# Recommender kernel: longer tail of steps, deferred output rows, five-bank head start for the last tile, table padding by DMA

A Trainium2 kernel in Tile, reviewed for correctness before it was run.

## The reference

~~~python
import numpy as np
import jax
import jax.numpy as jnp
def _softmax(x, axis=-1):
    return jax.nn.softmax(x, axis=axis)
def _gelu(x):
    return jax.nn.gelu(x, approximate=True)
def _silu(x):
    return jax.nn.silu(x)
def _sigmoid(x):
    return jax.nn.sigmoid(x)
def _layernorm(x, axis=-1, eps=1e-5):
    m = jnp.mean(x, axis=axis, keepdims=True)
    v = jnp.var(x, axis=axis, keepdims=True)
    return (x - m) / jnp.sqrt(v + eps)
def _scatter_add(tgt, idx, src, axis=0):
    return tgt.at[idx].add(src)
def _segment_sum(src, seg, n):
    return jax.ops.segment_sum(src, seg, n)
kernel_name = 'mk_rec_standalone_d1_rec_73007f'
def setup_inputs(seed: int = 0):
    np.random.seed(seed)
    _w = jnp.asarray
    def _rec_inputs():
        import jax
        import jax.numpy as jnp
        _rk = jax.random.key(seed)
        r_token_idx = jnp.stack([jax.random.randint(jax.random.fold_in(jax.random.fold_in(_rk, 1), 0), (16384,), 2, 50000, jnp.int32), jax.random.randint(jax.random.fold_in(jax.random.fold_in(_rk, 1), 1), (16384,), 10, 49996, jnp.int32), jax.random.randint(jax.random.fold_in(jax.random.fold_in(_rk, 1), 2), (16384,), 0, 49995, jnp.int32), jax.random.randint(jax.random.fold_in(jax.random.fold_in(_rk, 1), 3), (16384,), 2, 49991, jnp.int32), jax.random.randint(jax.random.fold_in(jax.random.fold_in(_rk, 1), 4), (16384,), 0, 49990, jnp.int32), jax.random.randint(jax.random.fold_in(jax.random.fold_in(_rk, 1), 5), (16384,), 6, 49999, jnp.int32), jax.random.randint(jax.random.fold_in(jax.random.fold_in(_rk, 1), 6), (16384,), 4, 50000, jnp.int32), jax.random.randint(jax.random.fold_in(jax.random.fold_in(_rk, 1), 7), (16384,), 1, 49993, jnp.int32), jax.random.randint(jax.random.fold_in(jax.random.fold_in(_rk, 1), 8), (16384,), 2, 49982, jnp.int32), jax.random.randint(jax.random.fold_in(jax.random.fold_in(_rk, 1), 9), (16384,), 0, 49993, jnp.int32), jax.random.randint(jax.random.fold_in(jax.random.fold_in(_rk, 1), 10), (16384,), 1, 49998, jnp.int32), jax.random.randint(jax.random.fold_in(jax.random.fold_in(_rk, 1), 11), (16384,), 4, 49998, jnp.int32), jax.random.randint(jax.random.fold_in(jax.random.fold_in(_rk, 1), 12), (16384,), 2, 49994, jnp.int32), jax.random.randint(jax.random.fold_in(jax.random.fold_in(_rk, 1), 13), (16384,), 7, 49996, jnp.int32), jax.random.randint(jax.random.fold_in(jax.random.fold_in(_rk, 1), 14), (16384,), 10, 49995, jnp.int32), jax.random.randint(jax.random.fold_in(jax.random.fold_in(_rk, 1), 15), (16384,), 1, 49995, jnp.int32), jax.random.randint(jax.random.fold_in(jax.random.fold_in(_rk, 1), 16), (16384,), 12, 49997, jnp.int32), jax.random.randint(jax.random.fold_in(jax.random.fold_in(_rk, 1), 17), (16384,), 19, 49995, jnp.int32), jax.random.randint(jax.random.fold_in(jax.random.fold_in(_rk, 1), 18), (16384,), 13, 49997, jnp.int32), jax.random.randint(jax.random.fold_in(jax.random.fold_in(_rk, 1), 19), (16384,), 5, 49991, jnp.int32), jax.random.randint(jax.random.fold_in(jax.random.fold_in(_rk, 1), 20), (16384,), 8, 49997, jnp.int32), jax.random.randint(jax.random.fold_in(jax.random.fold_in(_rk, 1), 21), (16384,), 8, 49997, jnp.int32), jax.random.randint(jax.random.fold_in(jax.random.fold_in(_rk, 1), 22), (16384,), 6, 49982, jnp.int32), jax.random.randint(jax.random.fold_in(jax.random.fold_in(_rk, 1), 23), (16384,), 2, 49999, jnp.int32), jax.random.randint(jax.random.fold_in(jax.random.fold_in(_rk, 1), 24), (16384,), 3, 49998, jnp.int32), jax.random.randint(jax.random.fold_in(jax.random.fold_in(_rk, 1), 25), (16384,), 4, 49991, jnp.int32), jax.random.randint(jax.random.fold_in(jax.random.fold_in(_rk, 1), 26), (16384,), 5, 50000, jnp.int32), jax.random.randint(jax.random.fold_in(jax.random.fold_in(_rk, 1), 27), (16384,), 3, 50000, jnp.int32), jax.random.randint(jax.random.fold_in(jax.random.fold_in(_rk, 1), 28), (16384,), 12, 49995, jnp.int32), jax.random.randint(jax.random.fold_in(jax.random.fold_in(_rk, 1), 29), (16384,), 8, 49989, jnp.int32), jax.random.randint(jax.random.fold_in(jax.random.fold_in(_rk, 1), 30), (16384,), 8, 50000, jnp.int32), jax.random.randint(jax.random.fold_in(jax.random.fold_in(_rk, 1), 31), (16384,), 0, 50000, jnp.int32)], axis=1)
        r_mh1_idx = jax.random.randint(jax.random.fold_in(_rk, 2), (16384, 20), 0, 1000, jnp.int32)
        r_mh2_idx = jnp.stack([jax.random.randint(jax.random.fold_in(jax.random.fold_in(_rk, 3), 0), (16384,), 0, 5000, jnp.int32), jax.random.randint(jax.random.fold_in(jax.random.fold_in(_rk, 3), 1), (16384,), 1, 5000, jnp.int32), jax.random.randint(jax.random.fold_in(jax.random.fold_in(_rk, 3), 2), (16384,), 0, 5000, jnp.int32), jax.random.randint(jax.random.fold_in(jax.random.fold_in(_rk, 3), 3), (16384,), 0, 5000, jnp.int32), jax.random.randint(jax.random.fold_in(jax.random.fold_in(_rk, 3), 4), (16384,), 1, 5000, jnp.int32), jax.random.randint(jax.random.fold_in(jax.random.fold_in(_rk, 3), 5), (16384,), 0, 4999, jnp.int32), jax.random.randint(jax.random.fold_in(jax.random.fold_in(_rk, 3), 6), (16384,), 0, 5000, jnp.int32), jax.random.randint(jax.random.fold_in(jax.random.fold_in(_rk, 3), 7), (16384,), 0, 5000, jnp.int32), jax.random.randint(jax.random.fold_in(jax.random.fold_in(_rk, 3), 8), (16384,), 0, 5000, jnp.int32), jax.random.randint(jax.random.fold_in(jax.random.fold_in(_rk, 3), 9), (16384,), 0, 5000, jnp.int32), jax.random.randint(jax.random.fold_in(jax.random.fold_in(_rk, 3), 10), (16384,), 0, 5000, jnp.int32), jax.random.randint(jax.random.fold_in(jax.random.fold_in(_rk, 3), 11), (16384,), 0, 5000, jnp.int32), jax.random.randint(jax.random.fold_in(jax.random.fold_in(_rk, 3), 12), (16384,), 0, 5000, jnp.int32), jax.random.randint(jax.random.fold_in(jax.random.fold_in(_rk, 3), 13), (16384,), 0, 4999, jnp.int32), jax.random.randint(jax.random.fold_in(jax.random.fold_in(_rk, 3), 14), (16384,), 0, 5000, jnp.int32), jax.random.randint(jax.random.fold_in(jax.random.fold_in(_rk, 3), 15), (16384,), 0, 5000, jnp.int32), jax.random.randint(jax.random.fold_in(jax.random.fold_in(_rk, 3), 16), (16384,), 0, 4999, jnp.int32), jax.random.randint(jax.random.fold_in(jax.random.fold_in(_rk, 3), 17), (16384,), 0, 5000, jnp.int32), jax.random.randint(jax.random.fold_in(jax.random.fold_in(_rk, 3), 18), (16384,), 0, 5000, jnp.int32), jax.random.randint(jax.random.fold_in(jax.random.fold_in(_rk, 3), 19), (16384,), 0, 4998, jnp.int32)], axis=1)
        r_mh3_idx = jnp.stack([jax.random.randint(jax.random.fold_in(jax.random.fold_in(_rk, 4), 0), (16384,), 4, 10000, jnp.int32), jax.random.randint(jax.random.fold_in(jax.random.fold_in(_rk, 4), 1), (16384,), 1, 10000, jnp.int32), jax.random.randint(jax.random.fold_in(jax.random.fold_in(_rk, 4), 2), (16384,), 2, 10000, jnp.int32), jax.random.randint(jax.random.fold_in(jax.random.fold_in(_rk, 4), 3), (16384,), 0, 9998, jnp.int32), jax.random.randint(jax.random.fold_in(jax.random.fold_in(_rk, 4), 4), (16384,), 0, 10000, jnp.int32), jax.random.randint(jax.random.fold_in(jax.random.fold_in(_rk, 4), 5), (16384,), 0, 9998, jnp.int32), jax.random.randint(jax.random.fold_in(jax.random.fold_in(_rk, 4), 6), (16384,), 2, 10000, jnp.int32), jax.random.randint(jax.random.fold_in(jax.random.fold_in(_rk, 4), 7), (16384,), 5, 10000, jnp.int32), jax.random.randint(jax.random.fold_in(jax.random.fold_in(_rk, 4), 8), (16384,), 1, 9999, jnp.int32), jax.random.randint(jax.random.fold_in(jax.random.fold_in(_rk, 4), 9), (16384,), 0, 10000, jnp.int32), jax.random.randint(jax.random.fold_in(jax.random.fold_in(_rk, 4), 10), (16384,), 0, 10000, jnp.int32), jax.random.randint(jax.random.fold_in(jax.random.fold_in(_rk, 4), 11), (16384,), 0, 9995, jnp.int32), jax.random.randint(jax.random.fold_in(jax.random.fold_in(_rk, 4), 12), (16384,), 0, 9998, jnp.int32), jax.random.randint(jax.random.fold_in(jax.random.fold_in(_rk, 4), 13), (16384,), 1, 9999, jnp.int32), jax.random.randint(jax.random.fold_in(jax.random.fold_in(_rk, 4), 14), (16384,), 0, 10000, jnp.int32), jax.random.randint(jax.random.fold_in(jax.random.fold_in(_rk, 4), 15), (16384,), 0, 10000, jnp.int32), jax.random.randint(jax.random.fold_in(jax.random.fold_in(_rk, 4), 16), (16384,), 0, 10000, jnp.int32), jax.random.randint(jax.random.fold_in(jax.random.fold_in(_rk, 4), 17), (16384,), 0, 10000, jnp.int32), jax.random.randint(jax.random.fold_in(jax.random.fold_in(_rk, 4), 18), (16384,), 0, 10000, jnp.int32), jax.random.randint(jax.random.fold_in(jax.random.fold_in(_rk, 4), 19), (16384,), 2, 9999, jnp.int32)], axis=1)
        r_oh1_idx = jax.random.randint(jax.random.fold_in(_rk, 5), (16384,), 0, 100, jnp.int32)
        r_oh2_idx = jax.random.randint(jax.random.fold_in(_rk, 6), (16384,), 0, 50, jnp.int32)
        r_oh3_idx = jax.random.randint(jax.random.fold_in(_rk, 7), (16384,), 0, 20, jnp.int32)
        r_oh4_idx = jax.random.randint(jax.random.fold_in(_rk, 8), (16384,), 0, 1000, jnp.int32)
        return r_token_idx, r_mh1_idx, r_mh2_idx, r_mh3_idx, r_oh1_idx, r_oh2_idx, r_oh3_idx, r_oh4_idx
    r_token_idx, r_mh1_idx, r_mh2_idx, r_mh3_idx, r_oh1_idx, r_oh2_idx, r_oh3_idx, r_oh4_idx = _rec_inputs()
    def _L0_rec_setup():
        import jax, jax.numpy as jnp
        import numpy as np
        B = 8192
        L_TOK, L_MH = (32, 20)
        EMB = 64
        TOK_V, TOK_D = (50000, 300)
        key = jax.random.key(seed)
        ks = iter(jax.random.split(key, 64))
        def ridx(hi, shape):
            return jax.random.randint(next(ks), shape, 0, hi, dtype=jnp.int32)
        def rn(shape, scale=0.02):
            return jax.random.normal(next(ks), shape, dtype=jnp.float32) * scale
        return {'token_idx': ridx(TOK_V, (B, L_TOK)), 'mh1_idx': ridx(1000, (B, L_MH)), 'mh2_idx': ridx(5000, (B, L_MH)), 'mh3_idx': ridx(10000, (B, L_MH)), 'oh1_idx': ridx(100, (B,)), 'oh2_idx': ridx(50, (B,)), 'oh3_idx': ridx(20, (B,)), 'oh4_idx': ridx(1000, (B,)), 'word_emb': rn((TOK_V, TOK_D), 1.0), 'emb_mh1': rn((1000, EMB)), 'emb_mh2': rn((5000, EMB)), 'emb_mh3': rn((10000, EMB)), 'emb_oh1': rn((100, EMB)), 'emb_oh2': rn((50, EMB)), 'emb_oh3': rn((20, EMB)), 'emb_oh4': rn((1000, EMB)), 'wide_mh1': rn((1000, 1)), 'wide_mh2': rn((5000, 1)), 'wide_mh3': rn((10000, 1)), 'wide_oh1': rn((100, 1)), 'wide_oh2': rn((50, 1)), 'wide_oh3': rn((20, 1)), 'wide_oh4': rn((1000, 1)), 'W1': rn((748, 1024)), 'b1': jnp.zeros((1024,), jnp.float32), 'W2': rn((1024, 512)), 'b2': jnp.zeros((512,), jnp.float32), 'W3': rn((512, 256)), 'b3': jnp.zeros((256,), jnp.float32), 'Wd': rn((256, 1)), 'bd': jnp.zeros((1,), jnp.float32)}
    _L0_rec_all = _L0_rec_setup()
    _L0_rec_in = {k: v for k, v in _L0_rec_all.items() if k in ('word_emb', 'emb_mh1', 'emb_mh2', 'emb_mh3', 'emb_oh1', 'emb_oh2', 'emb_oh3', 'emb_oh4', 'wide_mh1', 'wide_mh2', 'wide_mh3', 'wide_oh1', 'wide_oh2', 'wide_oh3', 'wide_oh4', 'W1', 'b1', 'W2', 'b2', 'W3', 'b3', 'Wd', 'bd', )}
    del _L0_rec_all
    return {
        "r_token_idx": r_token_idx,
        "r_mh1_idx": r_mh1_idx,
        "r_mh2_idx": r_mh2_idx,
        "r_mh3_idx": r_mh3_idx,
        "r_oh1_idx": r_oh1_idx,
        "r_oh2_idx": r_oh2_idx,
        "r_oh3_idx": r_oh3_idx,
        "r_oh4_idx": r_oh4_idx,
        "L0_rec_word_emb": _L0_rec_in["word_emb"],
        "L0_rec_emb_mh1": _L0_rec_in["emb_mh1"],
        "L0_rec_emb_mh2": _L0_rec_in["emb_mh2"],
        "L0_rec_emb_mh3": _L0_rec_in["emb_mh3"],
        "L0_rec_emb_oh1": _L0_rec_in["emb_oh1"],
        "L0_rec_emb_oh2": _L0_rec_in["emb_oh2"],
        "L0_rec_emb_oh3": _L0_rec_in["emb_oh3"],
        "L0_rec_emb_oh4": _L0_rec_in["emb_oh4"],
        "L0_rec_wide_mh1": _L0_rec_in["wide_mh1"],
        "L0_rec_wide_mh2": _L0_rec_in["wide_mh2"],
        "L0_rec_wide_mh3": _L0_rec_in["wide_mh3"],
        "L0_rec_wide_oh1": _L0_rec_in["wide_oh1"],
        "L0_rec_wide_oh2": _L0_rec_in["wide_oh2"],
        "L0_rec_wide_oh3": _L0_rec_in["wide_oh3"],
        "L0_rec_wide_oh4": _L0_rec_in["wide_oh4"],
        "L0_rec_W1": _L0_rec_in["W1"],
        "L0_rec_b1": _L0_rec_in["b1"],
        "L0_rec_W2": _L0_rec_in["W2"],
        "L0_rec_b2": _L0_rec_in["b2"],
        "L0_rec_W3": _L0_rec_in["W3"],
        "L0_rec_b3": _L0_rec_in["b3"],
        "L0_rec_Wd": _L0_rec_in["Wd"],
        "L0_rec_bd": _L0_rec_in["bd"],
    }
def reference(r_token_idx, r_mh1_idx, r_mh2_idx, r_mh3_idx, r_oh1_idx, r_oh2_idx, r_oh3_idx, r_oh4_idx, L0_rec_word_emb, L0_rec_emb_mh1, L0_rec_emb_mh2, L0_rec_emb_mh3, L0_rec_emb_oh1, L0_rec_emb_oh2, L0_rec_emb_oh3, L0_rec_emb_oh4, L0_rec_wide_mh1, L0_rec_wide_mh2, L0_rec_wide_mh3, L0_rec_wide_oh1, L0_rec_wide_oh2, L0_rec_wide_oh3, L0_rec_wide_oh4, L0_rec_W1, L0_rec_b1, L0_rec_W2, L0_rec_b2, L0_rec_W3, L0_rec_b3, L0_rec_Wd, L0_rec_bd):
    import jax
    import jax.numpy as jnp
    def _L0_rec_ref(token_idx, mh1_idx, mh2_idx, mh3_idx, oh1_idx, oh2_idx, oh3_idx, oh4_idx, word_emb, emb_mh1, emb_mh2, emb_mh3, emb_oh1, emb_oh2, emb_oh3, emb_oh4, wide_mh1, wide_mh2, wide_mh3, wide_oh1, wide_oh2, wide_oh3, wide_oh4, W1, b1, W2, b2, W3, b3, Wd, bd):
        import jax, jax.numpy as jnp
        import numpy as np
        B = 8192
        L_TOK, L_MH = (32, 20)
        EMB = 64
        TOK_V, TOK_D = (50000, 300)
        tok = word_emb[token_idx].mean(axis=1)
        e1 = emb_mh1[mh1_idx].mean(axis=1)
        e2 = emb_mh2[mh2_idx].mean(axis=1)
        e3 = emb_mh3[mh3_idx].mean(axis=1)
        o1 = emb_oh1[oh1_idx]
        o2 = emb_oh2[oh2_idx]
        o3 = emb_oh3[oh3_idx]
        o4 = emb_oh4[oh4_idx]
        emb = jnp.concatenate([tok, e1, e2, e3, o1, o2, o3, o4], axis=1)
        wide = (wide_mh1[mh1_idx].sum(axis=(1, 2)) + wide_mh2[mh2_idx].sum(axis=(1, 2)) + wide_mh3[mh3_idx].sum(axis=(1, 2)) + wide_oh1[oh1_idx][:, 0] + wide_oh2[oh2_idx][:, 0] + wide_oh3[oh3_idx][:, 0] + wide_oh4[oh4_idx][:, 0])[:, None]
        h = jax.nn.relu(emb @ W1 + b1)
        h = jax.nn.relu(h @ W2 + b2)
        h = jax.nn.relu(h @ W3 + b3)
        return jax.nn.sigmoid(h @ Wd + bd + wide)
    y = _L0_rec_ref(r_token_idx, r_mh1_idx, r_mh2_idx, r_mh3_idx, r_oh1_idx, r_oh2_idx, r_oh3_idx, r_oh4_idx, L0_rec_word_emb, L0_rec_emb_mh1, L0_rec_emb_mh2, L0_rec_emb_mh3, L0_rec_emb_oh1, L0_rec_emb_oh2, L0_rec_emb_oh3, L0_rec_emb_oh4, L0_rec_wide_mh1, L0_rec_wide_mh2, L0_rec_wide_mh3, L0_rec_wide_oh1, L0_rec_wide_oh2, L0_rec_wide_oh3, L0_rec_wide_oh4, L0_rec_W1, L0_rec_b1, L0_rec_W2, L0_rec_b2, L0_rec_W3, L0_rec_b3, L0_rec_Wd, L0_rec_bd)
    return y
~~~

## The kernel before

This version passed the check below.

~~~python
from contextlib import ExitStack
import concourse.bass as bass
import concourse.tile as tile
from concourse import mybir
from concourse.masks import make_identity
from concourse._compat import with_exitstack
F32 = mybir.dt.float32
BF16 = mybir.dt.bfloat16
FP8 = mybir.dt.float8e3
I32 = mybir.dt.int32
U32 = mybir.dt.uint32
U16 = mybir.dt.uint16
AF = mybir.ActivationFunctionType
ALU = mybir.AluOpType
AX = mybir.AxisListType
P = 128
N_TOK, TOK_D = 32, 300
N_MH, EMB = 20, 64
ROW = EMB + 1
D1, D2, D3 = 1024, 512, 256
TOK_GROUP = 2
TOK_LAG = 3
TOK_BUFS = 7
HOT_BUFS = 3
WAKE = 16
EARLY = 3
BLOCK = 256
LAYER_TILES = 3
LAST_TILES = 2
HALF = P // 2
UPPER = 256.0
COUNT = 64.0
N_SMALL = 3 * N_MH + 4
ONEHOT = 6
SPLIT = 7
PART = 3 * SPLIT
STEPS = -(-HALF // ONEHOT)
TABLE_PACE = 1.5
LAYER_TIME = 2.5
SMALL = ("e1", "o4", "e2", "e3", "o1", "o2", "o3")
WIDE_IN_FRONT = ("mh1", "mh3", "oh2", "oh4")
COLUMN = {f: k * ROW for k, f in enumerate(("e1", "e2", "e3", "o1", "o2", "o3", "o4"))}
TOK_AT = 7 * ROW
WIDE_AT = COLUMN["o4"]
G_COLS = TOK_AT + TOK_D
IDX_MH = N_TOK
IDX_COLS = N_TOK + N_SMALL
@with_exitstack
def tile_rec_kernel(
    ctx: ExitStack,
    tc: tile.TileContext,
    idx: bass.AP,
    word: bass.AP,
    mh1: bass.AP,
    mh2: bass.AP,
    mh3: bass.AP,
    oh1: bass.AP,
    oh2: bass.AP,
    oh3: bass.AP,
    oh4: bass.AP,
    w1: bass.AP,
    b1: bass.AP,
    w2: bass.AP,
    b2: bass.AP,
    w3: bass.AP,
    b3: bass.AP,
    wd: bass.AP,
    bd: bass.AP,
    out: bass.AP,
):
    nc = tc.nc
    B = out.shape[0]
    NSUB, N = BLOCK // P, LAYER_TILES * P
    M1, M2, M3 = D1 // P, D2 // P, D3 // P
    tables = {"e1": mh1, "o4": oh4, "e2": mh2, "e3": mh3, "o1": oh1, "o2": oh2, "o3": oh3}
    slices, n_h = {}, 0
    for f in SMALL:
        n = -(-tables[f].shape[0] // P)
        slices[f] = (n_h, n_h + n)
        n_h += n
    tokp = ctx.enter_context(tc.tile_pool(name="tok", bufs=TOK_BUFS))
    const = ctx.enter_context(tc.tile_pool(name="const", bufs=1))
    idxp = ctx.enter_context(tc.tile_pool(name="idx", bufs=3))
    keyp = ctx.enter_context(tc.tile_pool(name="keys", bufs=1))
    scp = ctx.enter_context(tc.tile_pool(name="sc", bufs=2))
    ohp = ctx.enter_context(tc.tile_pool(name="onehot", bufs=HOT_BUFS))
    cp = ctx.enter_context(tc.tile_pool(name="counts", bufs=2))
    gp = ctx.enter_context(tc.tile_pool(name="g", bufs=2))
    wp = ctx.enter_context(tc.tile_pool(name="wide", bufs=2))
    xp = ctx.enter_context(tc.tile_pool(name="x", bufs=2))
    hp = ctx.enter_context(tc.tile_pool(name="h", bufs=1))
    ps_h = ctx.enter_context(tc.tile_pool(name="ps_h", bufs=2, space=bass.MemoryType.PSUM))
    ps_c = ctx.enter_context(tc.tile_pool(name="ps_c", bufs=2, space=bass.MemoryType.PSUM))
    ps_g = ctx.enter_context(tc.tile_pool(name="ps_g", bufs=1, space=bass.MemoryType.PSUM))
    ps_v = ctx.enter_context(tc.tile_pool(name="ps_v", bufs=1, space=bass.MemoryType.PSUM))
    chunk_rows = [
        [(0, 300, 428)],
        [(0, 428, 556)],
        [(0, 556, 684)],
        [(1, 684, 748), (1 + EMB, 0, TOK_D - 2 * P)],
        [(0, TOK_D - 2 * P, TOK_D - P)],
        [(0, TOK_D - P, TOK_D)],
    ]
    chunk_k = [max(at + b - a for at, a, b in rows) for rows in chunk_rows]
    chunk_at = [1, 1 + 2 * ROW, 1 + 4 * ROW, WIDE_AT, G_COLS - 2 * P, G_COLS - P]
    NK = len(chunk_rows)
    N_EARLY = 3
    ident = const.tile([P, P], F32, name="ident")
    make_identity(nc, ident)
    ident_bf = const.tile([P, P], BF16, name="ident_bf")
    nc.vector.tensor_copy(ident_bf, ident)
    scale = const.tile([P, NK], F32, name="scale")
    nc.vector.memset(scale, 1.0)
    nc.vector.memset(scale[:, 0:1], 1.0 / N_MH)
    nc.vector.memset(scale[0:EMB, 1:2], 1.0 / N_MH)
    nc.vector.memset(scale[:, 4:6], 1.0 / N_TOK)
    nc.vector.tensor_reduce(scale[:, 3:4], ident[:, 0 : 1 + EMB], AX.X, ALU.add)
    nc.vector.tensor_scalar(
        scale[:, 3:4], scale[:, 3:4], 1.0 - 1.0 / N_TOK, 1.0 / N_TOK, op0=ALU.mult, op1=ALU.add
    )
    own = ps_v.tile([P, 512], F32, name="own")
    tok_sum = own[:, 128 : 128 + TOK_D]
    iota_i = keyp.tile([P, n_h], I32, name="iota_i", tag="low")
    nc.gpsimd.iota(iota_i, pattern=[[1, n_h]], base=0, channel_multiplier=0)
    iota_s = keyp.tile([P, n_h], BF16, name="iota_s", tag="keys")
    nc.vector.tensor_copy(iota_s, iota_i)
    nc.vector.tensor_copy(own[:, 0 : n_h // 2], iota_s.bitcast(F32))
    iota = own[:, 0 : n_h // 2].bitcast(BF16)
    first = const.tile([P, 2, N_SMALL], I32, name="first")
    lookups = [("e1", N_MH), ("e2", N_MH), ("e3", N_MH), ("o1", 1), ("o2", 1), ("o3", 1), ("o4", 1)]
    at = 0
    for f, n in lookups:
        nc.vector.memset(first[:, :, at : at + n], slices[f][0])
        at += n
    terms = const.tile([P, n_h, 3 * ROW], BF16, name="terms")
    minus_count = const.tile([P, P], BF16, name="minus_count")
    nc.vector.tensor_single_scalar(minus_count, ident, -1.0 / COUNT, op=ALU.mult)
    def load_tables(part0, tag):
        raw = hp.tile([P, PART, ROW], F32, name="raw", tag=tag)
        for f in SMALL:
            table, (h0, h1) = tables[f], slices[f]
            full, rest = divmod(table.shape[0], P)
            a, b = max(h0, part0), min(h0 + full, part0 + PART)
            if a < b:
                nc.sync.dma_start(
                    out=raw[:, a - part0 : b - part0, :],
                    in_=table[(a - h0) * P : (b - h0) * P, :].rearrange("(h p) d -> p h d", p=P),
                )
            if rest and part0 <= h0 + full < part0 + PART:
                nc.vector.memset(raw[:, h0 + full - part0, :], 0.0)
                nc.sync.dma_start(out=raw[0:rest, h0 + full - part0, :], in_=table[full * P :, :])
        return raw
    def convert_tables():
        tags = ("even", "odd")
        parts = range(0, n_h, PART)
        raws = [load_tables(parts[k], tags[k]) for k in range(2)]
        yield
        pieces = []
        for k, part0 in enumerate(parts):
            for at in range(part0, min(part0 + PART, n_h), SPLIT):
                pieces.append((k, at, min(at + SPLIT, part0 + PART, n_h)))
        def term(p, c):
            _, a, b = pieces[p]
            return terms[:, a:b, c * ROW : (c + 1) * ROW]
        def rows(p):
            k, a, b = pieces[p]
            return raws[k][:, a - parts[k] : b - parts[k], :]
        def make(p, c):
            if c == 0:
                nc.scalar.activation(term(p, 0), rows(p), AF.Copy, scale=COUNT)
                return
            _, a, b = pieces[p]
            left = ps_h.tile([P, SPLIT, ROW], F32, name="left", tag="ph")[:, 0 : b - a, :]
            nc.tensor.matmul(left, ident, rows(p), start=True, stop=False)
            for k in range(c):
                nc.tensor.matmul(left, minus_count, term(p, k), start=False, stop=(k == c - 1))
            nc.scalar.activation(term(p, c), left, AF.Copy, scale=COUNT)
        for step in range(len(pieces) + 2):
            for c in (2, 1, 0):
                if 0 <= step - c < len(pieces):
                    make(step - c, c)
            k, _, b = pieces[min(max(step - 2, 0), len(pieces) - 1)]
            if step >= 2 and b in parts and k + 2 < len(parts):
                raws.append(load_tables(parts[k + 2], tags[k % 2]))
            yield 1
    w1_sb = const.tile([P, NK, D1], F32, name="w1_sb")
    w2_sb = const.tile([P, M1, D2], F32, name="w2_sb")
    w3_sb = const.tile([P, M2, D3], F32, name="w3_sb")
    wd_sb = const.tile([P, M3], F32, name="wd_sb")
    b1_sb = const.tile([P, M1], F32, name="b1_sb")
    b2_sb = const.tile([P, M2], F32, name="b2_sb")
    b3_sb = const.tile([P, M3], F32, name="b3_sb")
    bd_sb = const.tile([1, 1], F32, name="bd_sb")
    def load_weights():
        nc.vector.memset(w1_sb[0:1, 3, :], 0.0)
        for k, rows in enumerate(chunk_rows):
            for at, a, b in rows:
                nc.sync.dma_start(out=w1_sb[at : at + b - a, k, :], in_=w1[a:b, :])
        nc.sync.dma_start(out=w2_sb, in_=w2.rearrange("(k p) m -> p k m", p=P))
        nc.sync.dma_start(out=w3_sb, in_=w3.rearrange("(k p) m -> p k m", p=P))
        for sb, dram in ((wd_sb, wd), (b1_sb, b1), (b2_sb, b2), (b3_sb, b3), (bd_sb, bd)):
            nc.sync.dma_start(out=sb, in_=dram)
    g_of = {}
    def features(t):
        if t not in g_of:
            g_of[t] = gp.tile([P, G_COLS], F32, name="g")
        return g_of[t]
    n_groups = N_TOK // TOK_GROUP
    n_all = B // P * n_groups + TOK_LAG
    summed = set()
    token_indices = {}
    def add_up(t, q, rows):
        a, b = rows[:, 0:TOK_D], rows[:, TOK_D : 2 * TOK_D]
        if q == 0:
            nc.vector.tensor_add(tok_sum, a, b)
        else:
            nc.vector.tensor_add(tok_sum, tok_sum, a)
            to = tok_sum
            if q == n_groups - 1:
                to = features(t)[:, TOK_AT:G_COLS]
                summed.add(t)
            nc.vector.tensor_add(to, tok_sum, b)
    def tokens():
        under_way = []
        for n in range(n_all):
            if n < n_all - TOK_LAG:
                t, q = divmod(n, n_groups)
                it = token_indices[t // NSUB][:, t % NSUB, :].bitcast(U32)
                rows = tokp.tile([P, TOK_GROUP * TOK_D], F32, name="tok_rows")
                for r in range(TOK_GROUP):
                    j = q * TOK_GROUP + r
                    nc.gpsimd.indirect_dma_start(
                        out=rows[:, r * TOK_D : (r + 1) * TOK_D],
                        out_offset=None,
                        in_=word,
                        in_offset=bass.IndirectOffsetOnAxis(ap=it[:, j : j + 1], axis=0),
                    )
                under_way.append((t, q, rows))
            if n >= TOK_LAG:
                add_up(*under_way.pop(0))
            yield 1
    def load_indices(blk):
        b0 = blk * BLOCK
        it = idxp.tile([P, NSUB, N_TOK], I32, name="it")
        nc.sync.dma_start(
            out=it, in_=idx[b0 : b0 + BLOCK, 0:N_TOK].rearrange("(s p) c -> p s c", p=P)
        )
        ix = keyp.tile([P, 2, N_SMALL], I32, name="ix")
        for s in range(NSUB):
            nc.sync.dma_start(
                out=ix[s * HALF : (s + 1) * HALF],
                in_=idx[b0 + s * P : b0 + (s + 1) * P, IDX_MH:IDX_COLS].rearrange(
                    "(p f) c -> p f c", f=2
                ),
            )
        token_indices[blk] = it
        return ix
    def lookup_keys(ix):
        low = keyp.tile([P, 2, N_SMALL], I32, name="low", tag="low")
        nc.vector.tensor_single_scalar(low, ix, P - 1, op=ALU.bitwise_and)
        nc.vector.tensor_single_scalar(ix, ix, 7, op=ALU.logical_shift_right)
        keys = keyp.tile([P, 2, 2 * N_SMALL], BF16, name="keys", tag="keys")
        view = keys.rearrange("p w (f c) -> p w f c", f=2)
        nc.vector.tensor_copy(view[:, 0], low)
        nc.vector.tensor_add(view[:, 1], ix, first)
        return keys
    def key_columns(keys):
        two = ps_c.tile([P, 2, 512], F32, name="pc")
        pk = two[:, 0, 0:P].bitcast(BF16).rearrange("p (w c) -> p w c", w=2)
        for w in range(2):
            nc.tensor.transpose(pk[:, w, :], keys[:, w, :], ident_bf)
        sc = scp.tile([P, P, 2, 2], BF16, name="sc")
        def evict():
            nc.vector.tensor_copy(
                sc.rearrange("p c w d -> p w c d"), pk.unsqueeze(3).to_broadcast([P, 2, P, 2])
            )
        return sc, evict
    def one_hots(sc, s, i):
        b = i * ONEHOT
        rows = min(ONEHOT, HALF - b)
        hot = ohp.tile([P, 2 * ONEHOT, n_h], BF16, name="hot")
        shape = [P, 2 * rows, n_h // 2, 2]
        at = s * HALF + b
        nc.vector.tensor_tensor(
            hot[:, 0 : 2 * rows, :].rearrange("p i (n d) -> p i n d", d=2),
            iota.rearrange("p (n d) -> p n d", d=2).unsqueeze(1).to_broadcast(shape),
            sc[:, at : at + rows].rearrange("p b w d -> p (b w) d").unsqueeze(2).to_broadcast(shape),
            ALU.is_equal,
        )
        upper = hot.rearrange("p (k w) n -> p k w n", w=2)[HALF:P, 0:rows, 0, 0:P]
        nc.scalar.activation(upper, upper, AF.Copy, scale=UPPER)
        return hot
    def counts(cnt, hot, i):
        b = i * ONEHOT
        rows = min(ONEHOT, HALF - b)
        n = rows // 2
        pc = ps_c.tile([P, 2, 512], F32, name="pc")
        for k in range(rows):
            at = k % n * n_h
            nc.tensor.matmul(
                pc[:, k // n, at : at + n_h], hot[:, 2 * k, 0:P], hot[:, 2 * k + 1, :], start=True, stop=True
            )
        nc.scalar.activation(
            cnt[:, :, b : b + rows].rearrange("l h (g k) -> l h g k", g=2),
            pc[:, :, 0 : n * n_h].rearrange("l g (k h) -> l h g k", h=n_h),
            AF.Copy,
        )
    def field_columns(g, pair):
        a, b = COLUMN[pair[0]], COLUMN[pair[-1]]
        by_field = g[:, 0:TOK_AT].rearrange("p (f d) -> p f d", d=ROW)
        return by_field[:, a // ROW : b // ROW + 1 : max((b - a) // ROW, 1)]
    def small_sums(t, cnt):
        by_slice = cnt.bitcast(FP8)
        for i in (0, 2, 4, 6):
            pair = SMALL[i : i + 2]
            n = len(pair)
            pg = ps_g.tile([P, 2, 3 * ROW], F32, name="pg")
            def evict(pair=pair, n=n, pg=pg):
                nc.vector.tensor_reduce(
                    field_columns(features(t), pair),
                    pg[:, 0:n, :].rearrange("p f (c d) -> p f d c", c=3),
                    AX.X,
                    ALU.add,
                )
            for j, f in enumerate(pair):
                h0, h1 = slices[f]
                for h in range(h0, h1):
                    nc.tensor.matmul(
                        pg[:, j, :], by_slice[:, h, :], terms[:, h, :], start=(h == h0), stop=(h == h1 - 1)
                    )
                    yield evict if f == pair[-1] and h == h1 - 1 else None
    def wide_term(g):
        wide = wp.tile([P, 1], F32, name="wide")
        nc.vector.tensor_reduce(
            wide,
            g[:, 2 * ROW - 1 : 8 * ROW - 1].rearrange("p (c d) -> p c d", d=2 * ROW)[:, :, 0:2],
            AX.XY,
            ALU.add,
        )
        nc.vector.tensor_add(g[:, WIDE_AT : WIDE_AT + 1], wide, g[:, 0:1])
    class Block:
        def __init__(self, first, n):
            self.first, self.n, self.missing = first, n * P, NK * n
            self.x = xp.tile([P, NK, N], F32, name="x")
        def transpose(self, t, ks):
            at = (t - self.first) * P
            g = features(t)
            n = 3
            banks = len(ks) // n
            if banks > 1:
                two = ps_c.tile([P, 2, 512], F32, name="pc")
            else:
                two = ps_h.tile([P, 1, n * P], F32, name="pt", tag="ph")
            pt = two[:, :, 0 : n * P].rearrange("p a (c b) -> p a c b", c=n)
            for j, k in enumerate(ks):
                c = chunk_at[k]
                nc.tensor.transpose(pt[:, j // n, j % n, :], g[:, c : c + P], ident)
            self.missing -= len(ks)
            def evict():
                nc.vector.tensor_tensor(
                    self.x[:, ks[0] : ks[-1] + 1, at : at + P].rearrange("p (a c) b -> p a c b", a=banks),
                    pt,
                    scale[:, ks[0] : ks[-1] + 1]
                    .rearrange("p (a c) -> p a c", a=banks)
                    .unsqueeze(3)
                    .to_broadcast([P, banks, n, P]),
                    ALU.mult,
                )
            return evict
        def chunk(self, k):
            return self.x[: chunk_k[k], k, 0 : self.n]
        def wide(self):
            return self.x[0:1, 3, 0 : self.n]
    def early_part(block):
        part = []
        for pair in range(2):
            two = ps_c.tile([P, 2, 512], F32, name="pc")
            for m in range(2):
                part.append(two[:, m, :])
                for k in range(N_EARLY):
                    nc.tensor.matmul(
                        part[-1][:, 0 : block.n],
                        w1_sb[: chunk_k[k], k, (2 * pair + m) * P : (2 * pair + m + 1) * P],
                        block.chunk(k),
                        start=(k == 0),
                        stop=False,
                    )
        return part
    pending = []
    def flush_outputs():
        while pending:
            pending.pop(0)()
    def layer(dst, weights, bias, srcs, n_out, part=None):
        n = srcs[0].shape[-1]
        for m in range(n_out):
            begun = part is not None and m < 4
            ph = part[m] if begun else ps_h.tile([P, N], F32, name="ph", tag="ph")
            for k, src in enumerate(srcs):
                if begun and k < N_EARLY:
                    continue
                if k == len(srcs) - 1:
                    flush_outputs()
                nc.tensor.matmul(
                    ph[:, 0:n],
                    weights[: src.shape[0], k, m * P : (m + 1) * P],
                    src,
                    start=(k == 0),
                    stop=(k == len(srcs) - 1),
                )
                if k < len(srcs) - 1:
                    yield 1
            def evict(m=m, ph=ph):
                nc.scalar.activation(dst[:, m, 0:n], ph[:, 0:n], AF.Relu, bias=bias[:, m : m + 1])
            pending.append(evict)
            yield 1
    def mlp(block, part=None):
        n = block.n
        h1 = hp.tile([P, M1, N], F32, name="h1", tag="odd")
        yield from layer(h1, w1_sb, b1_sb, [block.chunk(k) for k in range(NK)], M1, part)
        h2 = hp.tile([P, M2, N], F32, name="h2", tag="even")
        yield from layer(h2, w2_sb, b2_sb, [h1[:, k, 0:n] for k in range(M1)], M2)
        flush_outputs()
        h3 = hp.tile([P, M3 + 1, N], F32, name="h3", tag="odd")
        yield from layer(h3, w3_sb, b3_sb, [h2[:, k, 0:n] for k in range(M2)], M3)
        po = ps_h.tile([1, N], F32, name="po", tag="ph")
        for k in range(M3):
            if k == M3 - 1:
                flush_outputs()
            nc.tensor.matmul(
                po[:, 0:n], wd_sb[:, k : k + 1], h3[:, k, 0:n], start=(k == 0), stop=(k == M3 - 1)
            )
            yield 1
        y = h3[0:1, M3, 0:n]
        nc.vector.tensor_add(y, po[:, 0:n], block.wide())
        nc.scalar.activation(y, y, AF.Sigmoid, bias=bd_sb)
        b0 = block.first * P
        nc.sync.dma_start(out=out[b0 : b0 + n, :].rearrange("n o -> o n"), in_=y)
    class Paced:
        def __init__(self, gen, size=1):
            self.gen, self.size, self.done = gen, size, 0
        def to(self, size):
            while self.done < size:
                work = next(self.gen, self)
                if work is self:
                    return
                self.done += (work or 0) * self.size
        def finish(self):
            for _ in self.gen:
                pass
    n_of = {f: slices[f][1] - slices[f][0] for f in SMALL}
    sizes_of_pairs = [sum(n_of[f] for f in SMALL[i : i + 2]) for i in (0, 2, 4, 6)]
    large = -(-sizes_of_pairs[1] // 6)
    early_sums = {1: sizes_of_pairs[0], 9: sizes_of_pairs[2], **{i: large for i in range(3, 8)}}
    late_sums = {2: large, 10: sizes_of_pairs[3]}
    sums_done = [0]
    for i in range(STEPS):
        sums_done.append(min(sums_done[-1] + early_sums.get(i, 0) + late_sums.get(i, 0), n_h))
    later = []
    def run_sums(gen, n, step, due):
        for _ in range(n):
            evict = next(gen, None)
            if evict:
                later.append((due, evict))
    def flush(step):
        for entry in [e for e in later if e[0] <= step]:
            later.remove(entry)
            entry[1]()
    tiles = B // P
    n_steps = tiles * STEPS + WAKE
    mlp_work = NK * M1 + M1 * M2 + M2 * M3 + M3
    sizes = [LAYER_TILES] * ((tiles - LAST_TILES) // LAYER_TILES) + [1] * LAST_TILES
    ends = [n for k, size in enumerate(sizes) for n in [sum(sizes[: k + 1])] * size]
    block_of = {}
    def ready(t):
        return max(-(-(n_groups * (t + 1) + TOK_LAG) * n_steps // n_all) + 1, (t + 2) * STEPS + 2)
    def block_for(t):
        if t not in block_of:
            n = ends[t] - t
            block = Block(t, n)
            block_of.update({t + k: block for k in range(n)})
        return block_of[t]
    ctx.enter_context(tc.manual_schedule())
    ix = load_indices(0)
    toks = Paced(tokens())
    tables_on_chip = convert_tables()
    next(tables_on_chip)
    tables_on_chip = Paced(tables_on_chip)
    sc, evict = key_columns(lookup_keys(ix))
    evict()
    hot = one_hots(sc, 0, 0)
    layers, cnt, sums, waiting = None, None, None, []
    for step in range(n_steps):
        t, i = divmod(step, STEPS)
        s = t % NSUB
        blk = t // NSUB + 1
        more = blk * NSUB < tiles
        if i == 0:
            sums = small_sums(t - 1, cnt) if 1 <= t <= tiles else None
            if t < tiles:
                if s == 0 and t:
                    sc = next_sc
                cnt = cp.tile([P, n_h, HALF], U16, name="cnt", tag="counts")
        if t < tiles:
            hot_now = hot
            if more and s == 0 and i == 0:
                ix = load_indices(blk)
            if more and s == 0 and i == 8:
                next_keys = lookup_keys(ix)
            if i < STEPS - 1:
                hot = one_hots(sc, s, i + 1)
            elif t + 1 < tiles:
                hot = one_hots(next_sc if s == NSUB - 1 else sc, (s + 1) % NSUB, 0)
            flush_outputs()
            counts(cnt, hot_now, i)
            tables_on_chip.to(TABLE_PACE * (step - 2))
            if t == 1 and i == STEPS - 1:
                load_weights()
        else:
            flush_outputs()
        if sums:
            run_sums(sums, early_sums.get(i, 0), step, step)
        if waiting and step >= waiting[0][0]:
            _, k, ks = waiting[0]
            if k in summed or ks[0] < N_EARLY and k == tiles - 1:
                waiting.pop(0)
                block = block_for(k)
                later.append((step, block.transpose(k, ks)))
                if not block.missing:
                    flush(step)
                    if layers:
                        layers.finish()
                    layers = Paced(mlp(block), LAYER_TIME * block.n / P)
                    last = block.first + block.n // P
                    begin, left = step, min(ready(ends[last] - 1) if last < tiles else n_steps, n_steps - EARLY) - step
        toks.to(n_all * (step + 1) / n_steps)
        if t < tiles and more and s == 1 and i == 5:
            next_sc, evict = key_columns(next_keys)
            later.append((step, evict))
        ahead = 0
        if sums:
            ahead = n_h * (i + 1) / STEPS - sums_done[i + 1]
        if layers:
            layers.to(mlp_work * layers.size * (step + 1 - begin) / left + ahead)
        if sums:
            run_sums(sums, late_sums.get(i, 0), step, step + 1)
        flush(step)
        if i == 0 and 2 <= t <= tiles + 1:
            wide_term(features(t - 2))
            if t - 2 < tiles - 1:
                waiting.append((step + 2, t - 2, range(NK)))
            else:
                waiting.append((step + 1, t - 2, range(N_EARLY)))
                waiting.append((step + 2, t - 2, range(N_EARLY, NK)))
        if step == n_steps - EARLY:
            part = early_part(block_of[tiles - 1])
    layers.finish()
    for _, k, ks in waiting:
        block = block_for(k)
        block.transpose(k, ks)()
    Paced(mlp(block, part)).finish()
def kernel(**inputs):
    import numpy as np
    import concourse.bacc as bacc
    from concourse.bass_utils import run_bass_kernel_spmd
    a = {k: np.asarray(v) for k, v in inputs.items()}
    def w(name):
        return a["L0_rec_" + name]
    batch = a["r_token_idx"].shape[0]
    indices = [a["r_token_idx"], a["r_mh1_idx"], a["r_mh2_idx"], a["r_mh3_idx"]]
    indices += [a[f"r_oh{i}_idx"][:, None] for i in (1, 2, 3, 4)]
    laid = {"idx": np.concatenate(indices, axis=1), "word_emb": w("word_emb")}
    for t in ("mh1", "mh2", "mh3", "oh1", "oh2", "oh3", "oh4"):
        row = [w("emb_" + t), w("wide_" + t)]
        laid[t] = np.concatenate(row[::-1] if t in WIDE_IN_FRONT else row, axis=1)
    for i in (1, 2, 3):
        laid[f"W{i}"] = w(f"W{i}")
        laid[f"b{i}"] = w(f"b{i}").reshape(-1, P).T
    laid["Wd"] = w("Wd").reshape(-1, P).T
    laid["bd"] = w("bd").reshape(1, 1)
    nc = bacc.Bacc("TRN2", target_bir_lowering=False, num_devices=1)
    arrays, args = {}, []
    for name, x in laid.items():
        x = np.ascontiguousarray(x)
        arrays[f"in_{name}_dram"] = x
        args.append(
            nc.dram_tensor(
                f"in_{name}_dram", x.shape, mybir.dt.from_np(x.dtype), kind="ExternalInput"
            ).ap()
        )
    args.append(nc.dram_tensor("out_0_dram", (batch, 1), F32, kind="ExternalOutput").ap())
    with tile.TileContext(nc) as tc:
        tile_rec_kernel(tc, *args)
    r = run_bass_kernel_spmd(nc, [arrays], core_ids=[0])
    return r.results[0]["out_0_dram"]
~~~

## The change

The change lets the token gather trail the small-table sums further, so the loop runs 27 extra steps instead of 16, and the index and feature pools grow by one buffer each to cover that lag. The tail of the MLP is re-paced: a completed block queues until the previous MLP is done, and the last tile's x lives in an idle counts slot. Five output chunks of its first layer, instead of four, are begun before the tokens arrive. The final add, sigmoid and store of each block are deferred so that they do not hold up the engines, and the padding rows of the tables are zeroed by DMA instead of a VectorE memset.

~~~diff
--- before.py
+++ after.py
@@ -19,12 +19,13 @@
 ROW = EMB + 1
 D1, D2, D3 = 1024, 512, 256
 TOK_GROUP = 2
 TOK_LAG = 3
-TOK_BUFS = 7
+TOK_BUFS = 6
 HOT_BUFS = 3
-WAKE = 16
+WAKE = 27
 EARLY = 3
+LAST_LAYERS = 6
 BLOCK = 256
 LAYER_TILES = 3
 LAST_TILES = 2
 HALF = P // 2
@@ -79,14 +80,14 @@
         slices[f] = (n_h, n_h + n)
         n_h += n
     tokp = ctx.enter_context(tc.tile_pool(name="tok", bufs=TOK_BUFS))
     const = ctx.enter_context(tc.tile_pool(name="const", bufs=1))
-    idxp = ctx.enter_context(tc.tile_pool(name="idx", bufs=3))
+    idxp = ctx.enter_context(tc.tile_pool(name="idx", bufs=4))
     keyp = ctx.enter_context(tc.tile_pool(name="keys", bufs=1))
     scp = ctx.enter_context(tc.tile_pool(name="sc", bufs=2))
     ohp = ctx.enter_context(tc.tile_pool(name="onehot", bufs=HOT_BUFS))
     cp = ctx.enter_context(tc.tile_pool(name="counts", bufs=2))
-    gp = ctx.enter_context(tc.tile_pool(name="g", bufs=2))
+    gp = ctx.enter_context(tc.tile_pool(name="g", bufs=3))
     wp = ctx.enter_context(tc.tile_pool(name="wide", bufs=2))
     xp = ctx.enter_context(tc.tile_pool(name="x", bufs=2))
     hp = ctx.enter_context(tc.tile_pool(name="h", bufs=1))
     ps_h = ctx.enter_context(tc.tile_pool(name="ps_h", bufs=2, space=bass.MemoryType.PSUM))
@@ -134,8 +135,10 @@
         at += n
     terms = const.tile([P, n_h, 3 * ROW], BF16, name="terms")
     minus_count = const.tile([P, P], BF16, name="minus_count")
     nc.vector.tensor_single_scalar(minus_count, ident, -1.0 / COUNT, op=ALU.mult)
+    zeros = const.tile([P, ROW], F32, name="zeros")
+    nc.vector.memset(zeros, 0.0)
     def load_tables(part0, tag):
         raw = hp.tile([P, PART, ROW], F32, name="raw", tag=tag)
         for f in SMALL:
             table, (h0, h1) = tables[f], slices[f]
@@ -146,9 +149,9 @@
                     out=raw[:, a - part0 : b - part0, :],
                     in_=table[(a - h0) * P : (b - h0) * P, :].rearrange("(h p) d -> p h d", p=P),
                 )
             if rest and part0 <= h0 + full < part0 + PART:
-                nc.vector.memset(raw[:, h0 + full - part0, :], 0.0)
+                nc.sync.dma_start(out=raw[rest:P, h0 + full - part0, :], in_=zeros[rest:P, :])
                 nc.sync.dma_start(out=raw[0:rest, h0 + full - part0, :], in_=table[full * P :, :])
         return raw
     def convert_tables():
         tags = ("even", "odd")
@@ -340,9 +343,12 @@
         nc.vector.tensor_add(g[:, WIDE_AT : WIDE_AT + 1], wide, g[:, 0:1])
     class Block:
         def __init__(self, first, n):
             self.first, self.n, self.missing = first, n * P, NK * n
-            self.x = xp.tile([P, NK, N], F32, name="x")
+            if first + n < B // P:
+                self.x = xp.tile([P, NK, N], F32, name="x")
+            else:
+                self.x = cp.tile([P, NK, n * P], F32, name="x_last", tag="counts")
         def transpose(self, t, ks):
             at = (t - self.first) * P
             g = features(t)
             n = 3
@@ -374,27 +380,31 @@
     def early_part(block):
         part = []
         for pair in range(2):
             two = ps_c.tile([P, 2, 512], F32, name="pc")
-            for m in range(2):
-                part.append(two[:, m, :])
-                for k in range(N_EARLY):
-                    nc.tensor.matmul(
-                        part[-1][:, 0 : block.n],
-                        w1_sb[: chunk_k[k], k, (2 * pair + m) * P : (2 * pair + m + 1) * P],
-                        block.chunk(k),
-                        start=(k == 0),
-                        stop=False,
-                    )
+            part += [two[:, 0, :], two[:, 1, :]]
+        part.append(ps_g.tile([P, 2, 3 * ROW], F32, name="pg").rearrange("p f d -> p (f d)"))
+        for m, to in enumerate(part):
+            for k in range(N_EARLY):
+                nc.tensor.matmul(
+                    to[:, 0 : block.n],
+                    w1_sb[: chunk_k[k], k, m * P : (m + 1) * P],
+                    block.chunk(k),
+                    start=(k == 0),
+                    stop=False,
+                )
         return part
-    pending = []
+    pending, rows_out = [], []
+    def flush_rows():
+        while rows_out:
+            rows_out.pop(0)()
     def flush_outputs():
         while pending:
             pending.pop(0)()
     def layer(dst, weights, bias, srcs, n_out, part=None):
         n = srcs[0].shape[-1]
         for m in range(n_out):
-            begun = part is not None and m < 4
+            begun = part is not None and m < len(part)
             ph = part[m] if begun else ps_h.tile([P, N], F32, name="ph", tag="ph")
             for k, src in enumerate(srcs):
                 if begun and k < N_EARLY:
                     continue
@@ -414,8 +424,9 @@
             pending.append(evict)
             yield 1
     def mlp(block, part=None):
         n = block.n
+        flush_rows()
         h1 = hp.tile([P, M1, N], F32, name="h1", tag="odd")
         yield from layer(h1, w1_sb, b1_sb, [block.chunk(k) for k in range(NK)], M1, part)
         h2 = hp.tile([P, M2, N], F32, name="h2", tag="even")
         yield from layer(h2, w2_sb, b2_sb, [h1[:, k, 0:n] for k in range(M1)], M2)
@@ -429,13 +440,15 @@
             nc.tensor.matmul(
                 po[:, 0:n], wd_sb[:, k : k + 1], h3[:, k, 0:n], start=(k == 0), stop=(k == M3 - 1)
             )
             yield 1
-        y = h3[0:1, M3, 0:n]
-        nc.vector.tensor_add(y, po[:, 0:n], block.wide())
-        nc.scalar.activation(y, y, AF.Sigmoid, bias=bd_sb)
-        b0 = block.first * P
-        nc.sync.dma_start(out=out[b0 : b0 + n, :].rearrange("n o -> o n"), in_=y)
+        def finish():
+            y = h3[0:1, M3, 0:n]
+            nc.vector.tensor_add(y, po[:, 0:n], block.wide())
+            nc.scalar.activation(y, y, AF.Sigmoid, bias=bd_sb)
+            b0 = block.first * P
+            nc.sync.dma_start(out=out[b0 : b0 + n, :].rearrange("n o -> o n"), in_=y)
+        rows_out.append(finish)
     class Paced:
         def __init__(self, gen, size=1):
             self.gen, self.size, self.done = gen, size, 0
         def to(self, size):
@@ -472,8 +485,14 @@
     ends = [n for k, size in enumerate(sizes) for n in [sum(sizes[: k + 1])] * size]
     block_of = {}
     def ready(t):
         return max(-(-(n_groups * (t + 1) + TOK_LAG) * n_steps // n_all) + 1, (t + 2) * STEPS + 2)
+    def deadline(block):
+        last = block.first + block.n // P
+        ahead = tiles - 1 - last
+        if ahead == 1 and block.n > P:
+            return n_steps - LAST_LAYERS
+        return ready(ends[last] - 1) if ahead > 0 else n_steps
     def block_for(t):
         if t not in block_of:
             n = ends[t] - t
             block = Block(t, n)
@@ -487,9 +506,9 @@
     tables_on_chip = Paced(tables_on_chip)
     sc, evict = key_columns(lookup_keys(ix))
     evict()
     hot = one_hots(sc, 0, 0)
-    layers, cnt, sums, waiting = None, None, None, []
+    layers, cnt, sums, waiting, complete = None, None, None, [], []
     for step in range(n_steps):
         t, i = divmod(step, STEPS)
         s = t % NSUB
         blk = t // NSUB + 1
@@ -518,33 +537,41 @@
         else:
             flush_outputs()
         if sums:
             run_sums(sums, early_sums.get(i, 0), step, step)
+        outputs = list(rows_out)
         if waiting and step >= waiting[0][0]:
             _, k, ks = waiting[0]
             if k in summed or ks[0] < N_EARLY and k == tiles - 1:
                 waiting.pop(0)
                 block = block_for(k)
                 later.append((step, block.transpose(k, ks)))
                 if not block.missing:
-                    flush(step)
-                    if layers:
-                        layers.finish()
-                    layers = Paced(mlp(block), LAYER_TIME * block.n / P)
-                    last = block.first + block.n // P
-                    begin, left = step, min(ready(ends[last] - 1) if last < tiles else n_steps, n_steps - EARLY) - step
+                    complete.append(block)
+        if complete and (layers is None or layers.done >= layers.total or complete[0].first + complete[0].n // P < tiles - 1):
+            flush(step)
+            block = complete.pop(0)
+            if layers:
+                layers.finish()
+            layers = Paced(mlp(block), LAYER_TIME * block.n / P)
+            layers.total = mlp_work * layers.size
+            begin, left = step, max(deadline(block) - step, 1)
         toks.to(n_all * (step + 1) / n_steps)
         if t < tiles and more and s == 1 and i == 5:
             next_sc, evict = key_columns(next_keys)
             later.append((step, evict))
         ahead = 0
         if sums:
             ahead = n_h * (i + 1) / STEPS - sums_done[i + 1]
         if layers:
-            layers.to(mlp_work * layers.size * (step + 1 - begin) / left + ahead)
+            layers.to(mlp_work * layers.size * min((step + 1 - begin) / left, 1) + ahead)
+            if layers.done >= layers.total:
+                layers.finish()
         if sums:
             run_sums(sums, late_sums.get(i, 0), step, step + 1)
         flush(step)
+        if outputs and rows_out[: len(outputs)] == outputs:
+            flush_rows()
         if i == 0 and 2 <= t <= tiles + 1:
             wide_term(features(t - 2))
             if t - 2 < tiles - 1:
                 waiting.append((step + 2, t - 2, range(NK)))
@@ -552,13 +579,16 @@
                 waiting.append((step + 1, t - 2, range(N_EARLY)))
                 waiting.append((step + 2, t - 2, range(N_EARLY, NK)))
         if step == n_steps - EARLY:
             part = early_part(block_of[tiles - 1])
-    layers.finish()
+    while complete or layers:
+        layers.finish()
+        layers = Paced(mlp(complete.pop(0))) if complete else None
     for _, k, ks in waiting:
         block = block_for(k)
         block.transpose(k, ks)()
     Paced(mlp(block, part)).finish()
+    flush_rows()
 def kernel(**inputs):
     import numpy as np
     import concourse.bacc as bacc
     from concourse.bass_utils import run_bass_kernel_spmd
~~~

## The check

The check is the build for the chip, then a run in the instruction-level simulator with its race detector on. The run must end, and the outputs must be finite and agree with the reference within bounds. The ways it can end:

A. it passes
B. a data race: two accesses to the same memory (SBUF, PSUM or DRAM) that nothing orders
C. a semaphore race: a wait that different increments can meet, or an increment or clear that is not ordered with a wait and can change what the wait sees
D. deadlock or hang: instructions wait on each other for ever, whether the build finds the cycle, the simulator stops, or the run times out
E. NaN or inf turns up in an output or on the way
F. wrong values: finite, but they differ from the reference by more than the check allows
G. a read of memory that was never written or still holds another tile's data, or an access out of bounds
H. the build refuses the kernel: no space, an operand or instruction that the hardware rules do not allow, or a check of the builder such as low-precision accumulation
I. the chip stops the program with an error

## The review, before the run

The sizes are `tiles` = 128, `n_h` = 138, `STEPS` = 11, `n_steps` = 1435 and `n_all` = 2051.

**SBUF space.** Per partition, with each tile rounded up to 32 B:
- const 100896, tok 14400, idx 1024, keys 1600, sc 2048, onehot 9984
- counts 35328, g 9120, wide 64, x 18432, h 18432

The total is 211328, and the limit is about 208 KiB. The margin is about 1.5 KiB. `x_last` needs 3072 B in a 17664 B slot. PSUM is 2 + 4 + 1 + 1 = 8 banks, as before.

**Index tiles.** `it` of block b is last read near step 22.39(b+1). With four buffers its slot is rewritten at 22(b+3), which is later for every b up to 63. Three would have failed near the end.

**Feature tiles.** Tile t is summed once `toks` passes item 16t+18: t=124 near step 1400, 125 at 1411, 126 at 1423, 127 at 1434. `g` of 127 takes 124's slot near step 1409, after the transpose of 124. Three buffers suffice.

**x tiles.** Deferring `finish` extends the life of `block.wide()`. `flush_rows()` is the first statement of the next `mlp`, and the loop also flushes leftovers one step later. Block b+2 first writes x about 11 steps after that. Tile 126's x takes the slot of block 120–122. That block's row is flushed at step 1412, where the target 39.7 − 13.3 is positive, and the write comes at 1424.

**x_last.** It takes the slot of `cnt` 126, last read by step 1407. Its first write is at 1425, when the early transpose of 127 follows 126 out of `waiting`. `early_part` reads it at 1432.

**End sequence.**
- Block 123–125 starts at 1412 with deadline 1429; its 90 yields × 7.5 = 675 are reached exactly at 1428.
- Block 126 completes at 1424, waits in `complete`, starts at 1429 and ends at 1434.
- `layers.finish()` then runs the code behind the last yield.
- After the loop only `(1421, 127, range(3, 6))` is left in `waiting`; its tokens were summed at 1434.

**PSUM in the tail.** `early_part` holds both `pc` tiles and `pg`. The last `pc` user is the transpose of 126 at 1424. The last `pg` reduce is flushed at 1419. The later MLP of 126 and the late transpose use only `ph`. Each open accumulation has its own bank, so the zero-region rule on the Trainium skill's PSUM page is not violated. `begun = ... m < len(part)` matches five parts, and `k < N_EARLY` skips exactly the three matmuls already issued.

**`ph` slots (least trusted place).** At step 1425 the early transpose of 127 takes a `ph` tile while block 123's MLP runs, and its evict is emitted only at the end of the step. A following `ph` may wait for that evict. The evict runs on VectorE and depends only on matmuls already ahead of it, so no cycle forms. The old version had the same overlap at step 1420 and passed. After the loop, `po` of 126 is still unread when the last `pt` is written. The two fit the two slots, and `flush_rows()` frees `po` before the next `ph`.

**h slots.** `h1` reuses the slot of `h3`. The deferred read and store of `y` are emitted before any write of `h1`.

**Table padding.** `zeros[rest:P, :]` and `table[full * P :, :]` cover partitions rest..127 and 0..rest−1 of the slice, with no gap and no overlap. `zeros` is set by an earlier memset, and the DMA is tracked like the others. A DMA may start at any of these partitions.

**Control flow.** Steps with t = 129 and 130 find `sums` None and do no counting. `layers.total` is set for every Paced object the loop tests.

**Token buffers.** Six buffers against a lag of three leave no reuse hazard.

**Numerics.** The arithmetic and the order of each accumulation are unchanged.

Chances: A 88%, B 2%, C 1%, D 4%, E 1%, F 1%, G 1%, H 2%, I 0%.

Forecast: A.

## The result

The version passed the check. It also gave the right result on a Trainium2 chip.

## An earlier try

An earlier version of this change deadlocked:

~~~text
DeadlockException: Deadlock detected!
Tile x_60448 (needed by I-60478, InstTensorTensor from kernel.py::363) is waiting for a slot of tag 'x' (without tag= or offset=, a tile's tag is its name) of pool 'x' (bufs=2); all of that tag's slots are held by x_59238, x_60424.
Tile tok_rows_60522 (needed by I-60525, InstDMACopy from kernel.py::235) is waiting for a slot of tag 'tok_rows' (without tag= or offset=, a tile's tag is its name) of pool 'tok' (bufs=6); all of that tag's slots are held by tok_rows_60432, tok_rows_60453, tok_rows_60462, tok_rows_60480, tok_rows_60495, tok_rows_60513.
Tile ph_60551 (needed by I-60552, InstMatmult from kernel.py::410) is waiting for a slot of tag 'ph' (without tag= or offset=, a tile's tag is its name) of pool 'ps_h' (bufs=2); all of that tag's slots are held by po_60534, pt_60449.
If the tiles on a line above must be live at the same time, raise bufs= for their tag or give some of them another tag.
  line 618, in kernel: with tile.TileContext(nc) as tc:
~~~

From that version to this one:

~~~diff
--- before.py
+++ after.py
@@ -344,7 +344,10 @@
     class Block:
         def __init__(self, first, n):
             self.first, self.n, self.missing = first, n * P, NK * n
-            self.x = xp.tile([P, NK, N], F32, name="x")
+            if first + n < B // P:
+                self.x = xp.tile([P, NK, N], F32, name="x")
+            else:
+                self.x = cp.tile([P, NK, n * P], F32, name="x_last", tag="counts")
         def transpose(self, t, ks):
             at = (t - self.first) * P
             g = features(t)
~~~

## Why

**The last tile's x.** This place came closest to failing, and the earlier try decides it. That try differs only in one allocation: every block took `xp.tile([P, NK, N], F32, name="x")` from two slots.

The blocks at the end are tiles 123–125, 126 and 127.
- With 2051 token items over 1435 steps, tile 125 is summed at step 1411 and its block starts at step 1412. `return n_steps - LAST_LAYERS` gives it until 1429, so its 90 work units are done at step 1428.
- Tile 126 is transposed at 1424 and tile 127's early chunks at 1425.
- The last read of the first block's x is `block.wide()` in the deferred `finish`. It is emitted at 1429, when the next `mlp` opens with `flush_rows()`. Without the deferral it would have come at 1428, still after 1425, because the block's work is paced until then.

From 1425 to 1429 three x tiles are therefore needed. The message says the same: `x_60448` waits while `x_59238` and `x_60424` hold both slots.

By count, the waiting `InstTensorTensor` is the evict of tile 127's early transpose on VectorE. The `nc.vector.tensor_add(y, po[:, 0:n], block.wide())` that would free a slot is emitted later on the same engine. If `tc.manual_schedule()` keeps emitted order, that closes the cycle. The message does not name the holder's last reader, so this step is inferred.

The lines for `tok_rows` and `ph` fit as consequences. Token buffers are freed by adds behind the blocked evict. `pt_60449` waits for that evict, and `po_60534` for the deferred add.

The passing version allocates `cp.tile([P, NK, n * P], F32, name="x_last", tag="counts")`. The two last `cnt` tiles are read through steps 1406 and 1417, and x_last is first written at 1425. Its slot wait therefore looks only backwards.

**The feature tiles.** `gp` has three buffers. Tile 127's features are first written at step 1409, by the first small-table reduce. Tile 124, which held that slot, was transposed at 1401. With two buffers the reduce would wait for tile 125, whose last token add comes at 1411 on the same VectorE. By the counts that is another cycle (not run).

**The deferred row.** `flush_rows()` stands before `h1 = hp.tile(...)`. The add, the sigmoid and the store therefore use `h3` before the next `h1` writes the same `odd` slot. Emitted after the first h1 evict, the sigmoid would sit behind an activation that waits for it on ScalarE (not run).

**PSUM at the end.** `early_part` at step 1432 takes both `pc` tiles and `pg`. Their last earlier uses are the transpose at 1424 and the reduce flushed at 1417. `m < len(part)` continues exactly the five chunks begun. Each open sum has its own bank, so another chunk's start cannot clear its bits; the Trainium skill's page "PSUM — Partial Sum Buffer" gives that rule. A four left in `begun` would have computed chunk 4 again in full, with its own `start`, in a `ph` tile; its three early matmuls would have been wasted work and not wrong values (not run).

After the loop, tile 126's `po` and the last `pt` fill the two `ph` slots. The `pt` is evicted at once, and `flush_rows()` frees `po` before another `ph` is needed.

**The padding rows.** The zero DMA covers partitions `rest:P` and the table DMA `0:rest`. Together they write the whole slice once.

**Not settled.** No run shows which buffer counts have slack. With this schedule, the fourth `idx` buffer, the third `g` buffer and the sixth token buffer were each seen only at their present value; the version before ran other counts with `WAKE = 16`. The evidence also does not show whether a deadline later or earlier by a few steps would still build.

## On a chip

The version also gave the right result on a Trainium2 chip, as the result states. Nothing shown says whether the simulator would report engines meeting in one PSUM bank and quadrant, which the Trainium skill's page "PSUM — Partial Sum Buffer" describes as an error raised at run time. Nothing shown tells how often the chip run was repeated or how long it took.

## The review in hindsight

The forecast was right. The step that decided it is "It takes the slot of `cnt` 126, last read by step 1407. Its first write is at 1425". The earlier try shows that this allocation separates a pass from a deadlock.

The review did not say why x_last had to leave `xp`: block 123–125's x stays live until its row is flushed at 1429.

Under its least trusted place it says the evict "depends only on matmuls already ahead of it". An evict also depends on a slot for its destination, and in the earlier try that slot was missing. The claim holds here only because of the separate x_last count.

"The old version had the same overlap at step 1420 and passed" is weak support. By count, the old code was running block 126's MLP at that step and had finished block 123–125 at 1413, so an x slot was free.

"Three would have failed near the end", on index buffers, is overstated. The counts show the load of index block 63 emitted at step 1364 and the last gathers of block 60 at 1365. With three buffers that would make the sync queue wait for GpSimd; no cycle was shown, and three buffers were not run.

"The last `pg` reduce is flushed at 1419" is two steps late. After 16 and six times 20 matmuls only two of the 138 are left, and both are issued at `i` = 9, so the reduce is flushed at 1417. Nothing rests on the difference.

## What to carry to other kernels

When work is re-paced or a read is deferred, recount the life of every tile it touches, not only the tile it writes: here a one-row read of x at the end of a stretched MLP kept a whole x slot alive past the next two blocks' first writes. Under `tc.manual_schedule()`, for each slot wait, check that the releasing instruction is emitted before the waiting one if they share an engine, and that otherwise it does not depend on anything emitted behind the waiting one. An idle slot of another tag is a candidate for the extra tile if its last reader comes before the new tile's first write. In a deadlock message, look first for the line that the holders on the other lines wait for; those other lines may be consequences.
